# A change to a kernel

A Trainium2 kernel in raw Bass. Each change is traced through the code before it is run; then its result is given, and at the end why.

## The inputs

From the reference program:

~~~python
kernel_name = 'mk_conv_attn_hybrid_d4_conv_nhwc768_r4_4a4d87'
~~~

The reference program's inputs, by name, type and shape:

~~~text
x: float32 [4, 16, 16, 192]
L0_conv_ln1_w: float32 [192]
L0_conv_ln1_b: float32 [192]
L0_conv_qkv_w: float32 [192, 576]
L0_conv_qkv_b: float32 [576]
L0_conv_proj_w: float32 [192, 192]
L0_conv_proj_b: float32 [192]
L0_conv_rel_pos_h: float32 [27, 16]
L0_conv_rel_pos_w: float32 [27, 16]
L0_conv_ln2_w: float32 [192]
L0_conv_ln2_b: float32 [192]
L0_conv_fc1_w: float32 [192, 768]
L0_conv_fc1_b: float32 [768]
L0_conv_fc2_w: float32 [768, 192]
L0_conv_fc2_b: float32 [192]
L1_conv_w_qkv: float32 [192, 576]
L1_conv_b_qkv: float32 [576]
L1_conv_rel_pos_h: float32 [63, 16]
L1_conv_rel_pos_w: float32 [63, 16]
L1_conv_w_proj: float32 [192, 192]
L1_conv_b_proj: float32 [192]
L2_attn_wq: float32 [192, 192]
L2_attn_bq: float32 [192]
L2_attn_wk: float32 [192, 192]
L2_attn_bk: float32 [192]
L2_attn_wv: float32 [192, 192]
L2_attn_bv: float32 [192]
L2_attn_wo: float32 [192, 192]
L2_attn_bo: float32 [192]
L2_ffn_norm1_w: float32 [192]
L2_ffn_w_qkv: float32 [192, 288]
L2_ffn_w_out: float32 [192, 192]
L2_ffn_norm2_w: float32 [192]
L2_ffn_w_router: float32 [192, 16]
L2_ffn_w_gate_up: float32 [16, 192, 768]
L2_ffn_w_down: float32 [16, 384, 192]
L3_attn_w_q: float32 [192, 192]
L3_attn_w_k: float32 [192, 192]
L3_attn_w_v: float32 [192, 192]
L3_attn_w_o: float32 [192, 192]
L3_attn_w_ln1: float32 [192]
L3_attn_w_ln2: float32 [192]
L3_attn_w_ffn_w1: float32 [768, 192]
L3_attn_w_ffn_w2: float32 [192, 768]
L3_attn_w_ffn_w3: float32 [768, 192]
L3_ffn_Wg_s: float32 [1, 192, 384]
L3_ffn_Wu_s: float32 [1, 192, 384]
L3_ffn_Wd_s: float32 [1, 384, 192]
L3_ffn_Wg_r: float32 [8, 192, 384]
L3_ffn_Wu_r: float32 [8, 192, 384]
L3_ffn_Wd_r: float32 [8, 384, 192]
L3_ffn_W_router: float32 [192, 8]
L3_ffn_expert_bias: float32 [8]
~~~

## The kernel

This version passes the check below. Parts that the changes do not touch are left out, as marked.

~~~python
import math
from contextlib import ExitStack, contextmanager
import concourse.bass as bass
from concourse import mybir
F32 = mybir.dt.float32
BF16 = mybir.dt.bfloat16
I32 = mybir.dt.int32
U32 = mybir.dt.uint32
ALU = mybir.AluOpType
ACT = mybir.ActivationFunctionType
AX = mybir.AxisListType
IMAGES, SIDE, C = 4, 16, 192
TOKENS = SIDE * SIDE
P = 128
# ... lines 15 to 18 left out
HEADS, HD = 12, 16
CH = C // 2
VW = HD + 1
WS = 14
WN = WS * WS
WINDOWS = 4
# ... lines 25 to 28 left out
MAX_ROW = 48
# ... lines 30 to 34 left out
SHARED_FIRST = TILES // 2
WINDOW_BOX = [(0, 14, 0, 14), (0, 14, 14, 2), (14, 2, 0, 14), (14, 2, 14, 2)]
WINDOW_AT = [0, 196, 224, 252]
# ... lines 38 to 41 left out
        self.eng, self.sem, self.n = eng, sem, 0
# ... lines 43 to 56 left out
    def sem(name):
        sems.append(nc.alloc_semaphore(name=unique(names, name)))
        return sems[-1]
# ... lines 60 to 80 left out
    for _ in range(3):
# ... lines 82 to 91 left out
    for _ in rsqrt_steps(nc, chain, y, src, v, a, eps):
        pass
    chain.wait()
def normalise_steps(nc, chain, s, dst, src, eps, centre, inner=None, tiles=(0, PT)):
# ... lines 96 to 130 left out
def normalise(nc, chain, s, dst, src, eps, centre, inner=None, tiles=(0, PT)):
    for _ in normalise_steps(nc, chain, s, dst, src, eps, centre, inner, tiles):
# ... lines 133 to 136 left out
def turn_second_image(nc, pe, banks, src, ident, turned, normed):
    for c in range(2):
        for t in range(2):
            nc.tensor.transpose(banks[0:CH, c, t * P:(t + 1) * P], src[:, t, c * CH:(c + 1) * CH], ident[:, :])
    pe.wait_ge(normed, 1)
    for c in range(2):
        for t in range(2, PT):
            ins = nc.tensor.transpose(banks[0:CH, c, t * P:(t + 1) * P], src[:, t, c * CH:(c + 1) * CH], ident[:, :])
        ins.then_inc(turned, 1)
def turn_tiles(nc, banks, src, ident, turned, pe=None, tile_ready=None):
    for c in range(2):
        for t in range(PT):
            if c == 0 and tile_ready is not None:
                pe.wait_ge(tile_ready, t + 1)
            ins = nc.tensor.transpose(banks[0:CH, c, t * P:(t + 1) * P], src[:, t, c * CH:(c + 1) * CH], ident[:, :])
        ins.then_inc(turned, 1)
def dense(nc, out, lhs, rhs, n_rows=(CH, CH), pe=None, chunk_ready=None):
    for k, rows in enumerate(n_rows):
        if chunk_ready is not None:
            pe.wait_ge(chunk_ready, k + 1)
        ins = nc.tensor.matmul(out, lhs(k, rows), rhs(k, rows), start=(k == 0), stop=(k == 1))
# ... lines 158 to 165 left out
def first_loads(nc, env, d, w, blob):
    with stage(nc, env.names) as (block, sem):
        loaded, cast, cleared = sem("loaded"), sem("cast"), sem("cleared")
        @block.sync
        def _(sp):
            sp.dma_start(env.X[:], d["x"]).then_inc(loaded, 16)
            sp.dma_start(blob[:], d["small"]).then_inc(loaded, 16)
            for dst, src in w.loads[2:]:
                sp.dma_start(dst, src).then_inc(w.loaded, 16)
            sp.wait_ge(loaded, 32)
        @block.scalar
        def _(act):
            for dst, src in w.loads[0:2]:
                nc.scalar.dma_start(dst, src).then_inc(w.loaded, 16)
        @block.vector
        def _(dve):
            nc.vector.memset(env.banks[:, :, :].rearrange("p a b -> p (a b)"), 0.0).then_inc(cleared, 1)
            nc.vector.memset(env.ones[:, :], 1.0).then_inc(cleared, 1)
            nc.vector.memset(env.zeros[:, :], 0.0).then_inc(cleared, 1)
            nc.vector.memset(env.ones16[:, :], 1.0).then_inc(cleared, 1)
            dve.wait_ge(loaded, 32)
            nc.vector.tensor_copy(env.ident16[:, :], env.ident[:, :]).then_inc(cast, 1)
            nc.vector.tensor_copy(env.mask16[:, :, :], env.mask[:, None, :].to_broadcast([P, 2, P])).then_inc(cast, 1)
            nc.vector.tensor_scalar(env.above16[:, :], env.mask[:, :], 0.0, None, ALU.is_lt).then_inc(cast, 1)
            dve.wait_ge(cast, 3)
            dve.wait_ge(cleared, 4)
def relative_setup(nc, env, w, windows):
    with stage(nc, env.names) as (block, sem):
        loaded, win_made, steps, filled = w.loaded, sem("win_made"), sem("steps"), sem("filled")
        @block.sync
        def _(sp):
            start_loads(sp, w)
            for later in w.prefetch:
                for dst, src in later.loads:
                    sp.dma_start(dst, src).then_inc(later.loaded, 16)
            if not windows:
                sp.dma_start(env.slots_in.rearrange("(t p) c -> p t c", p=P),
                             env.zeros[:, None, :].to_broadcast([P, SLOT_TILES, C])).then_inc(env.slots_zeroed, 16)
            if not windows:
                sp.wait_ge(loaded, 16 * len(w.loads))
        @block.gpsimd
        def _(pool):
            chain = Chain(pool, filled)
# ... lines 209 to 214 stand in the diff
        if windows:
            @block.scalar
            def _(act):
                act.wait_ge(loaded, 16 * len(w.loads))
                for g in range(6):
                    nc.scalar.activation(w.K[:, g, 1, :], w.hot[:, :], ACT.Identity, bias=w.kpad[:, g:g + 1])
        if not windows:
            @block.tensor
            def _(pe):
                pe.wait_ge(loaded, 16 * len(w.loads))
                for n in range(2):
                    ins = nc.tensor.matmul(env.banks[0:CH, n, 0:TOKENS], w.rel[:, n, :], w.shrink[:, :],
                                           start=True, stop=True)
                ins.then_inc(win_made, 1)
        @block.vector
        def _(dve):
            chain = Chain(dve, steps)
            if windows:
                normalise(nc, chain, env.ahead_s, env.ahead, env.X[:, 0:PT, :], 1e-5, True)
# ... lines 234 to 246 left out
            if windows:
                for g in range(6):
                    chain.free(nc.vector.tensor_scalar(w.K[:, g, 0, :], w.hot[:, :], w.kpad[:, g:g + 1], None,
                                                       ALU.add))
            chain.wait()
def relative_project(nc, env, w, ip, windows):
    R, banks, ident = env.R, env.banks, env.ident
    n_vjobs = 8 if windows else PT
    with stage(nc, env.names) as (block, sem):
        steps = sem("steps")
        turned, xT_ready = sem("turned"), sem("xT_ready")
# ... lines 258 to 261 left out
        def queries_out(copy, g):
            bank, q = banks[:, (2 + n_vjobs + g) % 4, :], w.Q[:, g, :]
# ... lines 264 to 271 left out
        def _(dve):
            chain = Chain(dve, steps)
            if not windows:
                nc.vector.tensor_copy(R[:, :, :], env.X[:, span(ip * PT, PT), :]).then_inc(copied, 1)
                for c in range(2):
                    dve.wait_ge(turned, c + 1)
# ... lines 278 to 284 left out
                chain(nc.vector.tensor_tensor(w.gmv[:, :, 1], w.gmv[:, :, 1], w.ga[:, :], ALU.add))
# ... lines 286 to 293 left out
            for g in range(6):
                dve.wait_ge(k_done, g + 1)
                src = banks[:, 4 + g % 4, :]
                if windows:
                    for n, (h0, nh, w0, nw) in enumerate(WINDOW_BOX):
                        real = src.rearrange("p (m a b) -> p m a b", m=PAIR, b=SIDE)[:, :, h0:h0 + nh, w0:w0 + nw]
                        dst = w.K[:, g, :, n * WN:(n + 1) * WN].rearrange("p m (a b) -> p m a b", b=WS)[:, :, 0:nh, 0:nw]
                        hot = w.hot[:, n * WN:(n + 1) * WN].rearrange("p (a b) -> p a b", b=WS)[:, None, 0:nh, 0:nw]
# ... lines 302 to 312 left out
        def _(act):
            load_function(nc, env, ACT.Identity)
            for c in range(2):
                act.wait_ge(turned, c + 1)
# ... lines 317 to 344 left out
        if windows:
            @block.gpsimd
            def _(pool):
                nc.gpsimd.tensor_copy(R[:, :, :], env.X[:, span(ip * PT, PT), :]).then_inc(copied, 1)
                pool.wait_ge(copied, 1)
                chain = Chain(pool, xw_steps)
                pool.wait_ge(xT_ready, 2)
                for c in range(2):
                    for n, (h0, nh, w0, nw) in enumerate(WINDOW_BOX):
                        for m in range(PAIR):
                            src = w.xT[0:CH, c, m * TOKENS:(m + 1) * TOKENS].rearrange("p (a b) -> p a b", b=SIDE)
                            dst = w.xw[0:CH, c, m, n * WN:(n + 1) * WN].rearrange("p (a b) -> p a b", b=WS)
                            chain(nc.gpsimd.tensor_copy(dst[:, 0:nh, 0:nw], src[:, h0:h0 + nh, w0:w0 + nw]))
                pool.sem_inc(xw_ready, 1)
        @block.tensor
        def _(pe):
            if not windows:
                pe.wait_ge(copied, 1)
            turn_tiles(nc, banks, env.ahead if windows else R, ident, turned)
# ... lines 364 to 376 left out
            def values(j):
# ... lines 378 to 383 left out
                else:
                    for n in range(2):
                        m, at = divmod((2 * j + n) * 98, WINDOWS * WN)
                        ins = dense(nc, banks[0:98, a % 4, n * C:(n + 1) * C], lambda k, r: w.xw[0:r, k, m, at:at + 98],
                                    lambda k, r: w.wv[0:r, k, :], BIASED)
                ins.then_inc(a_done, 1)
            def relative(g):
# ... lines 391 to 397 left out
                row, c = 32 * (g % 3), g // 3
                q = w.qT[row:row + 32, c, :].rearrange("p (m a b) -> p m a b", m=PAIR, b=SIDE)
                o = banks[:, a % 4, :].rearrange("p (m a b) -> p m a b", m=PAIR, b=SIDE)
                for r in range(SIDE):
                    for s in range(2):
                        nc.tensor.matmul(o[64 * s:64 * s + 32, :, r, :], w.bd[row:row + 32, 0, r, s, :], q[:, :, r, :],
                                         start=True, stop=True)
                        ins = nc.tensor.matmul(o[64 * s + 32:64 * s + 64, :, :, r], w.bd[row:row + 32, 1, r, s, :],
# ... lines 406 to 413 left out
            for j in range(n_vjobs):
                values(j)
            for g in range(6):
                relative(g)
def attend_relative(nc, env, w, ip, windows):
# ... lines 419 to 431 stand in the diff
        def key_columns(n):
            if not windows:
                return [(0, TOKENS, 0, 0), (0, TOKENS, P, TOKENS)]
            if n == 0:
                return [(0, WN, 0, 0), (0, WN, 98, WN)]
            nq = WINDOW_BOX[n][1] * WINDOW_BOX[n][3]
            return [(WINDOW_AT[n], nq, n * WN + 98 * c, 2 * WN + 60 * c + WINDOW_AT[n] - WN) for c in range(2)]
        window_list = range(WINDOWS) if windows else range(1)
# ... lines 440 to 446 stand in the diff
            return 7 if m == 0 else 2 + t
        OUT_BANK = (7, 2)
        @block.tensor
        def _(pe):
            def scores(u):
                m, g = divmod(u, HP)
                q, k = w.Q[:, g, m * TOKENS:(m + 1) * TOKENS], w.K[:, g, m, :]
                if u >= (1 if windows else 2):
                    pe.wait_ge(max_ready, u if windows else u - 1)
                for t in range(2):
                    for hh in range(2):
                        r = slice(64 * hh, 64 * hh + 64)
                        ins = nc.tensor.matmul(banks[0:ck, s_banks(u) + hh, t * keys:(t + 1) * keys],
                                               q[r, t * ck:(t + 1) * ck], k[r, 0:keys], start=True, stop=True)
                if windows:
                    for n in range(1, WINDOWS):
                        nq = WINDOW_BOX[n][1] * WINDOW_BOX[n][3]
                        for hh in range(2):
                            r = slice(64 * hh, 64 * hh + 64)
                            ins = nc.tensor.matmul(banks[32 * (n - 1):32 * (n - 1) + nq, 2 + hh, 0:WN],
# ... lines 467 to 486 stand in the diff
                    for q0, nq, k0, at in key_columns(n):
                        for hh in range(2):
                            r = slice(64 * hh, 64 * hh + 64)
                            ins = nc.tensor.matmul(banks[0:ck, st_banks(u) + hh, at:at + nq], k[r, k0:k0 + ck],
                                                   q[r, q0:q0 + nq], start=True, stop=True)
                ins.then_inc(st_ready, 1)
            def weigh(G):
                m, g = divmod(G, 3)
# ... lines 495 to 497 left out
                for n in window_list:
                    for c, (q0, nq, k0, at) in enumerate(key_columns(n)):
                        for j in range(4):
                            u, h = 2 * G + j // 2, 4 * g + j
                            v = w.V[0:98, m * 8 + n * 2 + c, h, :] if windows else w.V[:, m * 2 + c, h, :]
                            ins = nc.tensor.matmul(banks[32 * j:32 * j + VW, 6, q0:q0 + nq], v,
                                                   w.PT[0:ck, u % 3, j % 2, at:at + nq], start=(c == 0), stop=(c == 1))
                ins.then_inc(pv_done, 1)
            def turn_outputs(m, t):
                pe.wait_ge(O_out, 3 * m + 3)
                if m == 0:
                    pe.wait_ge(misc_read, misc.index(("OM", t)))
                for g in range(3):
                    ins = nc.tensor.transpose(banks[:, om_bank(m, t), g * P:(g + 1) * P],
                                              w.Os[:, m, g, t * P:(t + 1) * P], ident[:, :])
                ins.then_inc(om_turned, 1)
            def turn_normed(m):
                pe.wait_ge(normed, 2 * m + 2)
                pe.wait_ge(misc_read, misc.index(("OT", m)))
                for t in range(2):
                    for c in range(2):
                        ins = nc.tensor.transpose(banks[0:CH, 7, c * TOKENS + t * P:c * TOKENS + (t + 1) * P],
                                                  w.On[:, t, c * CH:(c + 1) * CH], ident[:, :])
                ins.then_inc(o_turned, 1)
            def project(m):
                pe.wait_ge(OT_ready, m + 1)
                for t in range(2):
                    cols = slice(m * TOKENS + t * P, m * TOKENS + (t + 1) * P)
# ... lines 526 to 537 stand in the diff
                    weigh((s - LAG) // 2 - 1)
                first = s - (HP + LAG + 1)
                if first in (0, 1):
                    turn_outputs(0, first)
                if first == 2:
# ... lines 543 to 550 left out
        def _(act):
            load_function(nc, env, ACT.Exp)
            def exponent(u):
# ... lines 554 to 556 left out
                at = st_banks(u)
                nc.scalar.activation(w.PT[0:ck, u % 3, :, :], banks[0:ck, at:at + 2, :], ACT.Exp).then_inc(exp_ready, 1)
            def outputs(G):
                m, g = divmod(G, 3)
                act.wait_ge(pv_done, G + 1)
                nc.scalar.activation(w.Os[:, m, g, :], banks[:, 6, 0:TOKENS], ACT.Copy).then_inc(O_out, 1)
            def turned_back(m):
                act.wait_ge(o_turned, m + 1)
                src = banks[0:CH, 7, :].rearrange("p (c q) -> p c q", c=2)
                dst = w.OT[0:CH, :, m * TOKENS:(m + 1) * TOKENS]
# ... lines 567 to 574 left out
                if m == 0:
                    act.wait_ge(OT_ready, 1)
                    act.sem_inc(misc_read, 1)
            for s in range(LAG, U + LAG + 1):
                if s < U + LAG:
                    exponent(s - LAG)
                if s - LAG >= 2 and (s - LAG) % 2 == 0:
                    outputs((s - LAG) // 2 - 1)
# ... lines 583 to 597 stand in the diff
            other = env.X[:, span((1 - ip) * PT, PT), :]
            ahead = iter(())
            if windows == (ip == 0):
                ahead = normalise_steps(nc, chain, env.ahead_s, env.ahead, other, 1e-5, True)
# ... lines 602 to 631 stand in the diff
                dve.wait_ge(om_turned, 2 * m + t + 1)
                if m == 1:
                    dve.wait_ge(o_turned, 1)
                chain(nc.vector.reciprocal(w.rsum[:, t, :], OM[:, :, HD]))
                nc.vector.tensor_tensor(w.On[:, t, :].rearrange("p (h d) -> p h d", d=HD), OM[:, :, 0:HD],
                                        w.rsum[:, t, :, None].to_broadcast([P, HEADS, HD]), ALU.mult).then_inc(normed, 1)
                if m == 0:
                    dve.wait_ge(normed, t + 1)
                    dve.sem_inc(misc_read, 1)
            def residual(m):
                dve.wait_ge(projected, m + 1)
                r = R[:, 2 * m:2 * m + 2, :] if windows else env.X[:, span(ip * PT + 2 * m, 2), :]
                nc.vector.tensor_tensor(r, r, banks[:, OUT_BANK[m], 0:2 * C].rearrange("p (t c) -> p t c", c=C),
                                        ALU.add).then_inc(added, 1)
                dve.wait_ge(added, m + 1)
                if m == 0:
                    dve.sem_inc(misc_read, 1)
# ... lines 649 to 656 stand in the diff
                if first == 3:
                    residual(0)
                    if windows:
                        behind = normalise_steps(nc, chain, env.s, env.xn, R, 1e-5, True, tiles=(0, 2))
                for _ in range(0 if s < 2 else 3):
# ... lines 662 to 671 left out
class Layout:
# ... lines 673 to 677 left out
    def rows(self, t):
        return P if self.kind != "windows" else (98, 98, 68)[t]
    def width(self, t):
        return {"windows": WN, "full": TOKENS, "causal": (t + 1) * P}[self.kind]
# ... lines 682 to 697 left out
    def q(self, m, t, h, window):
        q = self.w.Q[0:self.rows_in, h, :]
        if self.kind != "windows":
            return self.tokens(q, m, t, window)
        at = m * TOKENS + (98 * t if window == 0 else WINDOW_AT[window])
        return q[:, at:at + (98 if window == 0 else WINDOW_BOX[window][1] * WINDOW_BOX[window][3])]
    def k(self, m, t, h, window):
# ... lines 705 to 709 left out
        return self.w.K[:, g, m, window * WN:(window + 1) * WN]
# ... lines 711 to 714 left out
def attend(nc, env, w, kind, ip, inner, into_x, behind_eps=None, behind_centre=False):
    R, banks, ident = env.R, env.banks, env.ident
    lay = Layout(kind, w)
    HP = HEADS // 2
    units = [(m, t, hp) for m in range(PAIR) for t in range(lay.tiles) for hp in range(HP)]
    U = len(units)
    ck = lay.chunk()
    with stage(nc, env.names) as (block, sem):
        scores_ready, max_ready, exp_ready = sem("scores_ready"), sem("max_ready"), sem("exp_ready")
        turned, copied, pv_done = sem("turned"), sem("copied"), sem("pv_done")
# ... lines 725 to 727 left out
        def ends_tile(u):
            return u // HP if 0 <= u < U and u % HP == HP - 1 else None
        def ends_image(u):
            return u // (HP * lay.tiles) if 0 <= u < U and (u + 1) % (HP * lay.tiles) == 0 else None
# ... lines 732 to 737 left out
        OM = banks[:, 7, 0:3 * P].rearrange("p (h d) -> p h d", d=32)
        @block.tensor
        def _(pe):
            for s in range(U + 10):
                if s < U:
# ... lines 743 to 752 left out
                    if kind != "causal":
                        ins.then_inc(scores_ready, 1)
# ... lines 755 to 770 left out
                if s < U and kind == "causal":
                    t = units[s][1]
                    nc.tensor.matmul(S(s)[:, :, t * P:(t + 1) * P], env.ident16[:, :], env.mask16[:, :, :],
                                     start=False, stop=True, skip_group_check=True).then_inc(scores_ready, 1)
                u = s - 2
                if 0 <= u < U:
                    m, t, hp = units[u]
                    rows = lay.rows(t)
# ... lines 779 to 785 left out
                    ins.then_inc(turned, 1)
                tile = ends_tile(s - 6)
                if tile is not None:
                    m, t, _ = units[s - 6]
                    rows = lay.rows(t)
# ... lines 791 to 800 left out
                if tile is not None:
                    m, t, _ = units[s - 8]
                    rows = lay.rows(t)
# ... lines 804 to 817 left out
        def _(act):
            load_function(nc, env, ACT.Exp)
            for s in range(U + 10):
                if s < U:
                    _, t, _ = units[s]
                    rows = lay.rows(t)
                    act.wait_ge(max_ready, s + 1)
                    if s >= 3:
                        act.wait_ge(turned, s - 2)
# ... lines 827 to 832 left out
                if tile is not None:
                    _, t, _ = units[s - 5]
                    rows = lay.rows(t)
# ... lines 836 to 838 left out
                    nc.scalar.activation(w.Os[:, tile % 2, :, 0:rows], O(tile)[:, :, 0:rows], ACT.Copy).then_inc(O_out, 1)
# ... lines 840 to 852 left out
        def _(dve):
# ... lines 854 to 858 left out
            for s in range(U + 10):
                if s < U:
                    _, t, _ = units[s]
                    rows = lay.rows(t)
                    dve.wait_ge(scores_ready, s + 1)
                    if s >= 4:
                        dve.wait_ge(exp_ready, s - 3)
                    nc.vector.tensor_reduce(w.nmax[0:rows, s % 4, :], S(s)[0:rows, :, 0:lay.width(t)], AX.X, ALU.max,
                                            negate=True).then_inc(max_ready, 1)
                u = s - 2
                if 0 <= u < U:
                    _, t, _ = units[u]
                    rows, n = lay.rows(t), 2 * lay.chunks(t)
                    dve.wait_ge(turned, u + 1)
                    if u >= 4:
                        dve.wait_ge(pv_done, u // 2 - 1)
                    nc.vector.tensor_copy(w.PT[0:ck, u % 4, 0:n, 0:rows], PTb(u)[0:ck, 0:n, 0:rows]).then_inc(copied, 1)
                tile = ends_tile(s - 7)
                if tile is not None:
                    _, t, _ = units[s - 7]
                    rows = lay.rows(t)
# ... lines 880 to 891 left out
                if m is not None:
                    dve.wait_ge(projected, m + 1)
                    r = env.X[:, span(ip * PT + 2 * m, 2), :] if into_x else R[:, 2 * m:2 * m + 2, :]
                    nc.vector.tensor_tensor(r, r, banks[:, 7, 0:2 * C].rearrange("p (t c) -> p t c", c=C),
                                            ALU.add).then_inc(added, 1)
# ... lines 897 to 912 left out
def causal_project(nc, env, w, ip, base_ln, rope, late_loads=(), late_loaded=None):
    R, xn, banks, ident = env.R, env.xn, env.banks, env.ident
# ... lines 915 to 919 left out
    with stage(nc, env.names) as (block, sem):
        steps = sem("steps")
        normed, turned, xT_ready = sem("normed"), sem("turned"), sem("xT_ready")
# ... lines 923 to 929 left out
            def _(sp):
                for dst, src in late_loads:
                    sp.dma_start(dst, src).then_inc(late_loaded, 16)
# ... lines 933 to 965 left out
            def _(pool):
                nc.gpsimd.tensor_copy(R[:, :, :], env.ahead[:, :, :]).then_inc(copied, 1)
                pool.wait_ge(copied, 1)
        @block.scalar
        def _(act):
            for c in range(2):
                act.wait_ge(turned, c + 1)
# ... lines 973 to 991 left out
        def _(pe):
            if base_ln:
                turn_tiles(nc, banks, xn, ident, turned, pe, normed)
            else:
                turn_tiles(nc, banks, env.ahead, ident, turned)
            def values():
                for t in range(PT):
                    ins = dense(nc, banks[:, t // 2, t % 2 * NKV * HD:(t % 2 + 1) * NKV * HD],
                                lambda k, r: w.xT[0:r, k, t * P:(t + 1) * P], lambda k, r: w.wv[0:r, k, 0:NKV * HD], w.in_rows)
                    if t % 2 == 1:
                        ins.then_inc(v_done, 1)
            for i, (n, c, sw) in enumerate(products):
                if i == 2 * per:
                    values()
                if i >= 6:
                    pe.wait_ge(bank_read, i - 5)
                at = ((n * per + sw) * 2 + c) * CH
                dense(nc, bank(i), lambda k, r: w.wqk[0:r, k, at:at + CH], lambda k, r: w.xT[0:r, k, :],
                      w.in_rows, pe, xT_ready if i == 0 else None).then_inc(product_done, 1)
def causal_setup(nc, env, w, before=None):
# ... lines 1012 to 1016 left out
        def _(sp):
            if before is not None:
                for q in range(TILES // 2):
                    sp.wait_ge(gathered[q], 64)
            start_loads(sp, w)
            sp.wait_ge(w.loaded, 16 * len(w.loads))
        @block.gpsimd
        def _(pool):
            if before is not None:
                gather(nc, env, before, gathered)
            chain = Chain(pool, filled)
            chain(nc.gpsimd.memset(w.V[:, :, :, HD:VW], 1.0))
            chain(nc.gpsimd.memset(w.xT[CH:CH + 1, 1, :], 1.0))
            chain(nc.gpsimd.memset(w.OT[CH:CH + 1, 1, :], 1.0))
            if w.tile_expert is not None:
                chain(nc.gpsimd.memset(w.route_xT[CH:CH + 1, 1, :], 1.0))
                for lo, hi in shared_tiles(8):
                    chain(nc.gpsimd.memset(w.tile_expert[:, lo:hi], 8))
        if before is not None:
            @block.vector
            def _(dve):
                chain = Chain(dve, steps)
                for q in range(TILES // 2):
                    combine(nc, dve, chain, env, before, gathered, q)
                    if 2 * q + 2 == PT:
                        normalise(nc, chain, env.ahead_s, env.ahead, env.X[:, 0:PT, :], 1e-5, True, 1e-5)
def feed_forward(nc, env, w, ip, gated):
    R, xn, banks, ident = env.R, env.xn, env.banks, env.ident
    NF = FF // P
    with stage(nc, env.names) as (block, sem):
        steps = sem("steps")
        normed, turned, xT_ready = sem("normed"), sem("turned"), sem("xT_ready")
        up_done, act_done, h_ready, out_done = sem("up_done"), sem("act_done"), sem("h_ready"), sem("out_done")
        @block.vector
        def _(dve):
            chain = Chain(dve, steps)
            normalise(nc, chain, env.s, xn, R, 1e-5, not gated, tiles=(2, PT))
            dve.sem_inc(normed, 1)
            if gated:
                for f in range(NF):
                    dve.wait_ge(act_done, f + 1)
                    nc.vector.tensor_tensor(w.hT[:, f, :], w.sg[:, f % 2, :], banks[:, 2 + f % 2, :],
                                            ALU.mult).then_inc(h_ready, 1)
            for t in range(PT):
                dve.wait_ge(out_done, t + 1)
                chain.free(nc.vector.tensor_tensor(R[:, t, :], R[:, t, :], banks[:, 4 + t, 0:C], ALU.add))
            chain.wait()
            store_residual(nc, chain, env, ip, gated)
        @block.scalar
        def _(act):
            load_function(nc, env, ACT.Silu if gated else ACT.Gelu)
            act.wait_ge(w.ffn_loaded, 16 * len(w.ffn_loads))
            for c in range(2):
                act.wait_ge(turned, c + 1)
                nc.scalar.activation(w.xT[0:CH, c, :], banks[0:CH, c, :], ACT.Identity, scale=w.fnw[:, c:c + 1],
                                     bias=0.0 if gated else w.fnb[:, c:c + 1]).then_inc(xT_ready, 1)
            for f in range(NF):
                act.wait_ge(up_done, f + 1)
                if gated:
                    if f >= 2:
                        act.wait_ge(h_ready, f - 1)
                    nc.scalar.activation(w.sg[:, f % 2, :], banks[:, f % 2, :], ACT.Silu).then_inc(act_done, 1)
                else:
                    nc.scalar.activation(w.hT[:, f, :], banks[:, f % 4, :], ACT.Gelu).then_inc(h_ready, 1)
# ... lines 1081 to 1106 left out
def route(nc, env, w, ip, first):
    R, xn, banks, ident, E = env.R, env.xn, env.banks, env.ident, w.experts
    with stage(nc, env.names) as (block, sem):
        steps = sem("steps")
        normed, turned, xT_ready, kept = sem("normed"), sem("turned"), sem("xT_ready"), sem("kept")
# ... lines 1112 to 1139 left out
        def _(pool):
            pool.wait_ge(normed, 1)
            nc.gpsimd.tensor_copy(w.M[:, span(ip * PT, PT), :], xn[:, :, :]).then_inc(kept, 1)
            pool.wait_ge(kept, 1)
        @block.scalar
        def _(act):
            load_function(nc, env, ACT.Exp)
            for c in range(2):
                act.wait_ge(turned, c + 1)
                nc.scalar.activation(w.xT[0:CH, c, :], banks[0:CH, c, :],
                                     ACT.Identity if first else ACT.Copy,
                                     scale=w.nw2[:, c:c + 1] if first else 1.0).then_inc(xT_ready, 1)
            act.wait_ge(margin_ready, 1)
            nc.scalar.activation(w.margin[:, :], w.margin[:, :], ACT.Exp).then_inc(exp_done, 1)
        @block.tensor
        def _(pe):
            if first:
                turn_second_image(nc, pe, banks, xn, ident, turned, normed)
            else:
                pe.wait_ge(normed, 1)
                turn_tiles(nc, banks, xn, ident, turned)
            for t in range(PT):
                ins = dense(nc, banks[:, 2, t * E:(t + 1) * E], lambda k, r: w.xT[0:r, k, t * P:(t + 1) * P],
                            lambda k, r: w.wr[0:r, k, :], w.r_rows, pe, xT_ready if t == 0 else None)
            ins.then_inc(logits_done, 1)
# ... lines 1165 to 1173 left out
def sort_tokens(nc, env, w):
    banks, E = env.banks, w.experts
    with stage(nc, env.names) as (block, sem):
# ... lines 1177 to 1179 left out
        def _(dve):
# ... lines 1181 to 1198 left out
            at = SHARED_FIRST if w.shared else 0
# ... lines 1200 to 1213 left out
        def _(pe):
            pe.wait_ge(picked, 1)
            hit = w.hit16[:, :, :].rearrange("p a e -> p (a e)")
            nc.tensor.matmul(banks[:, 0, 0:PICKS * E], env.above16[:, :], hit, start=True, stop=True)
            nc.tensor.matmul(banks[:, 1, 0:PICKS * E], env.ones16[:, :], hit, start=True, stop=True).then_inc(counted, 1)
        if not w.shared:
            @block.gpsimd
            def _(pool):
                pool.wait_ge(env.slots_zeroed, 16)
                pool.wait_ge(slots_ready, 1)
                scatter(nc, env, w, scattered)
                pool.wait_ge(scattered, 16 * PICKS)
        @block.sync
        def _(sp):
            for dst, src in w.last_loads:
                sp.dma_start(dst, src).then_inc(w.experts_loaded, 16)
            for dst, src in w.next_loads:
                sp.dma_start(dst, src).then_inc(w.next_loaded, 16)
            if w.shared:
                sp.wait_ge(env.slots_zeroed, 16)
                for (lo, hi), t in zip(shared_tiles(E), (0, SHARED_FIRST)):
                    dst = env.slots_in[lo * P:hi * P, :].rearrange("(t p) c -> p t c", p=P)
                    sp.dma_start(dst, w.M[:, t:t + hi - lo, :]).then_inc(shared_in, 16)
                sp.wait_ge(shared_in, 32)
# ... lines 1238 to 1272 left out
def experts(nc, env, w):
    banks, ident, E = env.banks, env.ident, w.experts
    NF = EF // P
    with stage(nc, env.names) as (block, sem):
# ... lines 1277 to 1284 left out
        def _(sp):
            def rows(dram, i):
                r = slice(i * P, (i + 1) * P) if isinstance(i, int) else bass.ds(i * P, P)
                return dram[r, :]
            def load(i, par, half):
                if w.shared and isinstance(i, int) and i == SHARED_FIRST:
                    sp.wait_ge(scattered, 16 * PICKS)
                sp.wait_ge(x_turned, i + 1)
                sp.dma_start(w.xin[:, par, :], rows(env.slots_in, i)).then_inc(x_loaded[par], 16)
            def store(i, par, half):
                sp.wait_ge(y_out, i + 2)
                sp.dma_start(rows(env.slots_out, i), w.y[:, par, :]).then_inc(y_stored[par], 16)
            pipeline(sp, SLOT_TILES, ((load, 0), (store, 5)))
            sp.wait_ge(y_stored[0], 16 * ((SLOT_TILES + 1) // 2))
            sp.wait_ge(y_stored[1], 16 * (SLOT_TILES // 2))
            if w.shared:
                for (lo, hi), t in zip(shared_tiles(E), (0, SHARED_FIRST)):
                    src = env.slots_out[lo * P:hi * P, :].rearrange("(t p) c -> p t c", p=P)
                    sp.dma_start(w.shared_y[:, t:t + hi - lo, :], src).then_inc(shared_out, 16)
        @block.tensor
        def _(pe):
            def expert_of(i):
                at = slice(i, i + 1) if isinstance(i, int) else bass.ds(i, 1)
# ... lines 1308 to 1370 left out
        def _(dve):
            def hidden(i, par, half):
                dve.wait_ge(silu_done, i + 1)
                dve.wait_ge(h_turned, i + 1)
                nc.vector.tensor_tensor(w.h[:, par, :], w.sg[:, par, :], banks[:, 3 + 2 * par, 0:EF],
                                        ALU.mult).then_inc(h_done, 1)
            def h_evacuate(i, par, half):
                dve.wait_ge(h_turned, i + 3)
                dve.wait_ge(down_done, i + 1)
                nc.vector.tensor_copy(w.ehT[:, par, :, :].rearrange("p f t -> p (f t)"),
                                      banks[:, 6, 0:NF * P]).then_inc(hT_out, 1)
            dve.sem_inc(h_done, 2)
            dve.sem_inc(hT_out, 1)
            pipeline(dve, SLOT_TILES, ((hidden, 1), (h_evacuate, 2)))
            chain = Chain(dve, summed)
            if w.shared:
                for q in range(TILES // 2):
                    combine(nc, dve, chain, env, w, gathered, q)
                dve.wait_ge(shared_out, 32)
                chain(nc.vector.tensor_tensor(env.X[:, :, :], env.X[:, :, :], w.shared_y[:, :, :], ALU.add))
        @block.gpsimd
        def _(pool):
            if w.shared:
                scatter(nc, env, w, scattered)
                done = SHARED_FIRST + SORTED_TILES[E]
                pool.wait_ge(y_stored[0], 16 * ((done + 1) // 2))
                pool.wait_ge(y_stored[1], 16 * (done // 2))
                gather(nc, env, w, gathered)
class Env:
    pass
SMALL = (("ident", P, (P,)), ("mask", P, (P,)), ("iota", P, (SLOT_TILES + 1,)), ("qslot", CH, (2, HD)), ("odd", CH, (2,)),
# ... lines 1402 to 1408 left out
    return sum(math.prod(dims) for _, _, dims in BLOBS[name])
def blob_views(blob, name):
    views, at = {}, 0
    for part, rows, dims in BLOBS[name]:
        width = math.prod(dims)
        v = blob[0:rows, at:at + width]
        views[part] = v if len(dims) == 1 else v.rearrange("p (a b) -> p a b", a=dims[0])
        at += width
    return views
def _blob(np, a, name):
    blob = np.zeros((P, blob_width(name)), np.float32)
    at = 0
    for name, rows, dims in BLOBS[name]:
        width = math.prod(dims)
        blob[0:rows, at:at + width] = a[name].reshape(rows, width)
        at += width
    return blob
def build(nc, d, out):
# ... lines 1427 to 1430 left out
        def sb(name, shape, dt=F32):
            return stack.enter_context(nc.sbuf_tensor(unique(env.names, name), shape, dt))
        return sb
    with ctx:
        sb = allocator(ctx)
        env.banks = ctx.enter_context(nc.psum_tensor("banks", [P, 8, BANK], F32))
        env.X, env.R, env.xn = sb("X", [P, TILES, C]), sb("R", [P, PT, C]), sb("xn", [P, PT, C])
        blob = sb("small", [P, blob_width("small")])
        env.small = blob_views(blob, "small")
        env.ident, env.mask, env.iota = env.small["ident"], env.small["mask"], env.small["iota"]
# ... lines 1441 to 1444 left out
        env.slots_in = nc.dram_tensor("slots_in", (SLOT_TILES * P, C), F32, kind="Internal").ap()
        env.slots_out = nc.dram_tensor("slots_out", (SLOT_TILES * P, C), F32, kind="Internal").ap()
        env.slots_zeroed = nc.alloc_semaphore(name="slots_zeroed")
        env.s, env.ahead_s, env.ahead = Scratch(sb), Scratch(sb), sb("ahead", [P, PT, C])
        def relative_buffers(w, sb):
# ... lines 1450 to 1456 stand in the diff
            w.work = sb("work", [P, 6 * TOKENS + 16 * P])
            w.Pr = w.work[:, 0:6 * TOKENS].rearrange("p (u h k) -> p u h k", u=3, h=2)
            w.PT = w.work[:, 6 * TOKENS:].rearrange("p (u s q) -> p u s q", u=4, q=P)
            w.hT = w.work[:, 0:FF // P * PN].rearrange("p (f n) -> p f n", n=PN)
            w.nmax, w.rsum = sb("nmax", [P, 4, 2]), sb("rsum", [P, 2, HEADS])
            w.Os = sb("Os", [P, 2, 3, P])
            w.On, w.OT, w.xT = sb("On", [P, 2, C]), sb("OT", [CH + 1, 2, PN]), sb("xT", [CH + 1, 2, PN])
# ... lines 1464 to 1476 left out
        def relative_weights(w, load, layer, windows):
            weights = load("weights", [CH + 1, 2, 3 * C + 6 * P], layer + "_weights", bias=True)
            w.wq, w.wk, w.wv, w.wo = side_by_side(weights, (C, 6 * P, C, C))
            w.hot = load("hot", [P, WINDOWS * WN if windows else TOKENS], layer + "_hot")
# ... lines 1481 to 1506 left out
        for layer, windows in (("L0", True), ("L1", False)):
            with ExitStack() as stack:
# ... lines 1509 to 1518 left out
                w.Q = sb("Q", [P, HEADS // 2, PN])
                w.in_rows = w.out_rows = BIASED
                w.kv_heads = HEADS
                if windows:
# ... lines 1523 to 1528 left out
                    w.K, w.V = sb("K", [P, 6, PAIR, WINDOWS * WN]), sb("V", [98, 8 * PAIR, HEADS, VW])
                    w.xw = sb("xw", [CH + 1, 2, PAIR, WINDOWS * WN])
# ... lines 1531 to 1563 left out
                    w.Q = sb("Q", [CH, HEADS, PN])
# ... lines 1565 to 1616 left out
        with stage(nc, env.names) as (block, sem):
            written = sem("written")
            @block.sync
            def _(sp):
                sp.dma_start(out, env.X[:]).then_inc(written, 16)
                sp.wait_ge(written, 16)
# ... lines 1623 to 1646 left out
    x.logits, x.margin, x.g0, x.g1 = sb("logits", [P, PT, n]), sb("margin", [P, PT]), sb("g0", [P, PT]), sb("g1", [P, PT])
# ... lines 1648 to 1685 left out
def _shrink(np, n_in, n_out):
    inv = np.float32(n_in) / np.float32(n_out)
    at = (np.arange(n_out, dtype=np.float32) + np.float32(0.5)) * inv - np.float32(0.5)
# ... lines 1689 to 1691 left out
def _constants(np):
# ... lines 1693 to 1708 left out
    at = np.arange(SIDE)[:, None] - np.arange(SIDE)[None, :] + SIDE - 1
# ... lines 1710 to 1717 left out
def _lay_out(np, i):
# ... lines 1719 to 1727 left out
    row = np.arange(SIDE) % WS
    at = row[:, None] - np.arange(WS)[None, :] + WS - 1
# ... lines 1730 to 1764 left out
        for part, _, _ in parts:
            del a[part]
    return {k: np.ascontiguousarray(v) for k, v in a.items()}
def kernel(**inputs):
# ... lines 1769 to 1773 left out
    dram = {k: nc.dram_tensor("in_" + k, v.shape, F32, kind="ExternalInput").ap() for k, v in arrays.items()}
# ... lines 1775 to 1779 left out
~~~

## The check

Each version is built for the chip and then run in the instruction-level simulator with its race detector on. The run must end, and the outputs must be finite and agree with the reference within bounds. A version can fail by a data race, a semaphore race, a deadlock, NaN or inf, wrong values, a read of memory that it has not written, or a refusal by the build. The simulator fills memory that was never written with NaN and refuses most reads of bytes that still belong to an earlier tile.

## Change 1, to the kernel above

~~~diff
--- before.py
+++ after.py
@@ -209,6 +209,7 @@
             chain(nc.gpsimd.memset(w.V[:, :, :, HD:VW], 1.0))
             chain(nc.gpsimd.memset(w.xT[CH:CH + 1, 1, :], 1.0))
             chain(nc.gpsimd.memset(w.OT[CH:CH + 1, 1, :], 1.0))
+            chain(nc.gpsimd.memset(w.nmax[:, :, :, :], 0.0))
             if windows:
                 chain(nc.gpsimd.memset(w.xw[0:CH, :, :, :], 0.0))
                 chain(nc.gpsimd.memset(w.xw[CH:CH + 1, 1, :, :], 1.0))
@@ -419,13 +420,12 @@
     R, banks, ident = env.R, env.banks, env.ident
     HP = HEADS // 2
     U = PAIR * HP
-    LAG = 5
+    LAG = 3
     ck = 98 if windows else P
     tile_rows = (98, 98, 68) if windows else (P, P)
     keys = WN if windows else TOKENS
     with stage(nc, env.names) as (block, sem):
-        scores_ready, max_ready, max_turned, NT_out = sem("scores_ready"), sem("max_ready"), sem("max_turned"), sem("NT_out")
-        max_in = [sem(f"max_in_{b}") for b in range(U // 3)]
+        scores_ready, max_ready, max_turned, max_in = sem("scores_ready"), sem("max_ready"), sem("max_turned"), sem("max_in")
         st_ready, exp_ready, pv_done, O_out = sem("st_ready"), sem("exp_ready"), sem("pv_done"), sem("O_out")
         om_turned, normed, o_turned, OT_ready = sem("om_turned"), sem("normed"), sem("o_turned"), sem("OT_ready")
         projected, added, steps, misc_read = sem("projected"), sem("added"), sem("steps"), sem("misc_read")
@@ -440,7 +440,7 @@
         def s_banks(u):
             return 0 if windows else 2 * (u % 2)
         def st_banks(u):
-            return 0 if u >= U - 4 and u % 2 == 0 else 4
+            return 0 if u >= U - 2 and u % 2 == 0 else 4
         def st_before(u):
             return [v for v in range(u) if st_banks(v) == st_banks(u)][-1:]
         def om_bank(m, t):
@@ -467,20 +467,18 @@
                                                    q[r, WINDOW_AT[n]:WINDOW_AT[n] + nq], k[r, n * WN:(n + 1) * WN],
                                                    start=True, stop=True)
                 ins.then_inc(scores_ready, 1)
-            def turn_max(b):
-                pe.wait_ge(max_ready, 3 * b + 3)
-                pe.wait_ge(misc_read, misc.index(("NT", b)))
+            def turn_max(u):
+                pe.wait_ge(max_ready, u + 1)
+                pe.wait_ge(misc_read, misc.index(("max", u)))
                 at = 0
                 for t, rows in enumerate(tile_rows):
-                    ins = nc.tensor.transpose(banks[0:6, 7, at:at + rows],
-                                              w.nmax[0:rows, b % 2, t, :, :].rearrange("p s g -> p (s g)"),
-                                              ident[0:rows, 0:rows])
+                    ins = nc.tensor.transpose(banks[:, 7, at:at + rows], w.nmax[0:rows, u % 2, t, :], ident[0:rows, 0:rows])
                     at += rows
                 ins.then_inc(max_turned, 1)
             def scores_turned(u):
                 m, g = divmod(u, HP)
                 q, k = w.Q[:, g, m * TOKENS:(m + 1) * TOKENS], w.K[:, g, m, :]
-                pe.wait_ge(max_in[u // 3], 32)
+                pe.wait_ge(max_in, u + 1)
                 for v in st_before(u):
                     pe.wait_ge(exp_ready, v + 1)
                 for n in window_list:
@@ -526,12 +524,13 @@
                     ins = dense(nc, banks[:, OUT_BANK[m], t * C:(t + 1) * C], lambda k, r: w.OT[0:r, k, cols],
                                 lambda k, r: w.wo[0:r, k, :], w.out_rows)
                 ins.then_inc(projected, 1)
-            misc = [("NT", 0), ("NT", 1), ("NT", 2), ("NT", 3), ("OM", 0), ("OM", 1), ("OT", 0), ("out", 0), ("OT", 1)]
+            misc = [("max", u) for u in range(10)] + [("OM", 0), ("max", 10), ("OM", 1), ("max", 11),
+                                                      ("OT", 0), ("out", 0), ("OT", 1)]
             for s in range(U + LAG + 1):
                 if s < U:
                     scores(s)
-                if s % 3 == 0 and 3 <= s <= U:
-                    turn_max(s // 3 - 1)
+                if 1 <= s <= U:
+                    turn_max(s - 1)
                 if LAG <= s < U + LAG:
                     scores_turned(s - LAG)
                 if s - LAG >= 2 and (s - LAG) % 2 == 0:
@@ -583,15 +582,6 @@
                 if s == HP + LAG + 1 + 2:
                     turned_back(0)
             turned_back(1)
-        @block.sync
-        def _(sp):
-            for b in range(U // 3):
-                m, g0 = divmod(3 * b, HP)
-                sp.wait_ge(NT_out, b + 1)
-                for hh in range(2):
-                    row = 64 * hh + MAX_ROW
-                    sp.dma_start(w.Q[row:row + 1, g0:g0 + 3, m * TOKENS:(m + 1) * TOKENS],
-                                 w.NT[3 * hh:3 * hh + 3, b % 2, :]).then_inc(max_in[b], 16)
         @block.vector
         def _(dve):
             chain = Chain(dve, steps)
@@ -602,30 +592,32 @@
             behind = iter(())
             def maxima(u):
                 m, g = divmod(u, HP)
-                b, at = u // 3, s_banks(u)
+                at = s_banks(u)
                 dve.wait_ge(scores_ready, u + 1)
-                if u % 3 == 0 and b >= 2:
-                    dve.wait_ge(max_turned, b - 1)
-                out = w.nmax[0:ck, b % 2, 0:2, :, g % 3].rearrange("p t s -> p s t")
+                if u >= 2:
+                    dve.wait_ge(max_turned, u - 1)
+                rows_of_max = slice(MAX_ROW, P, 64)
+                out = w.nmax[0:ck, u % 2, 0:2, rows_of_max].rearrange("p t s -> p s t")
                 ins = nc.vector.tensor_reduce(
                     out, banks[0:ck, at:at + 2, 0:2 * keys].rearrange("p s (t k) -> p s t k", t=2), AX.X, ALU.max, negate=True)
                 if windows:
-                    ins = nc.vector.tensor_reduce(w.nmax[0:68, b % 2, 2, :, g % 3], banks[0:68, 2:4, 0:WN], AX.X, ALU.max,
+                    ins = nc.vector.tensor_reduce(w.nmax[0:68, u % 2, 2, rows_of_max], banks[0:68, 2:4, 0:WN], AX.X, ALU.max,
                                                   negate=True)
                 ins.then_inc(max_ready, 1)
-            def turned_maxima(b):
-                dve.wait_ge(max_turned, b + 1)
-                if b >= 2:
-                    dve.wait_ge(max_in[b - 2], 32)
+            def turned_maxima(u):
+                m, g = divmod(u, HP)
+                q, turned = w.Q[:, g, m * TOKENS:(m + 1) * TOKENS], banks[:, 7, :]
+                dve.wait_ge(max_turned, u + 1)
                 if windows:
-                    nc.vector.tensor_copy(w.NT[:, b % 2, 0:WN], banks[0:6, 7, 0:WN])
-                    nc.vector.tensor_copy(w.NT[:, b % 2, WN:WN + 56].rearrange("p (n q) -> p n q", n=2),
-                                          banks[0:6, 7, WN:WN + 64].rearrange("p (n q) -> p n q", n=2)[:, :, 0:28])
-                    ins = nc.vector.tensor_copy(w.NT[:, b % 2, WN + 56:TOKENS], banks[0:6, 7, WN + 64:WN + 68])
+                    nc.vector.tensor_tensor(q[:, 0:WN], q[:, 0:WN], turned[:, 0:WN], ALU.add)
+                    pair = q[:, WN:WN + 56].rearrange("p (n q) -> p n q", n=2)
+                    nc.vector.tensor_tensor(pair, pair, turned[:, WN:WN + 64].rearrange("p (n q) -> p n q", n=2)[:, :, 0:28],
+                                            ALU.add)
+                    ins = nc.vector.tensor_tensor(q[:, WN + 56:], q[:, WN + 56:], turned[:, WN + 64:WN + 68], ALU.add)
                 else:
-                    ins = nc.vector.tensor_copy(w.NT[:, b % 2, :], banks[0:6, 7, 0:TOKENS])
-                ins.then_inc(NT_out, 1)
-                dve.wait_ge(NT_out, b + 1)
+                    ins = nc.vector.tensor_tensor(q, q, turned[:, 0:TOKENS], ALU.add)
+                ins.then_inc(max_in, 1)
+                dve.wait_ge(max_in, u + 1)
                 dve.sem_inc(misc_read, 1)
             def divide(m, t):
                 OM = banks[:, om_bank(m, t), 0:3 * P].rearrange("p (h d) -> p h d", d=32)
@@ -649,8 +641,8 @@
             for s in range(U + LAG + 1):
                 if s < U:
                     maxima(s)
-                if s % 3 == 0 and 3 <= s <= U:
-                    turned_maxima(s // 3 - 1)
+                if 1 <= s <= U:
+                    turned_maxima(s - 1)
                 first = s - (HP + LAG + 1)
                 if first in (0, 1):
                     divide(0, first)
@@ -1450,7 +1442,7 @@
             w.work = sb("work", [P, 3 * 2 * BANK])
             w.PT = w.work[:, :].rearrange("p (u h n) -> p u h n", u=3, h=2)
             w.hT = w.work[:, 0:FF // P * PN].rearrange("p (f n) -> p f n", n=PN)
-            w.nmax, w.NT = sb("nmax", [P, 2, 3, 2, 3]), sb("NT", [6, 2, TOKENS])
+            w.nmax = sb("nmax", [P, 2, 3, P])
             w.rsum, w.Os = sb("rsum", [P, 2, HEADS]), sb("Os", [P, PAIR, 3, TOKENS])
             w.On, w.OT, w.xT = sb("On", [P, 2, C]), sb("OT", [CH + 1, 2, PN]), sb("xT", [CH + 1, 2, PN])
         def attention_buffers(w, sb):
~~~

### Trace

1. The hunks in order.
 - Setup: a Pool memset of all of `w.nmax` to 0.0.
 - `LAG` goes from 5 to 3. `NT_out` goes, and `max_in` becomes one semaphore instead of four.
 - `st_banks` uses bank 0 from U-2 instead of U-4.
 - `turn_max(u)` runs per unit and transposes 128 columns into bank 7. `scores_turned` waits on `max_in` u+1.
 - `misc` gets 17 entries, and `turn_max` runs at s=1..12.
 - The SP block of row DMAs into `w.Q` goes.
 - `maxima` writes columns 48 and 112 of `nmax`. `turned_maxima(u)` adds bank 7 into `w.Q`.
 - Buffers: `nmax` becomes [P,2,3,128] and `NT` goes.

2. Zeroing of `nmax`. The transpose reads `w.nmax[0:rows, u % 2, t, :]`, which is 128 columns, while `maxima` writes only `slice(MAX_ROW, P, 64)`, columns 48 and 112. Who writes the other 126? The added memset covers every partition, slot, t and column. It is an SBUF write from Pool, which is legal. It goes through `chain(...)`; the body of Chain is left out. `relative_setup` also has `chain.free(...)` and `chain.wait()` apart, so the bare `chain(...)` is likely the waiting form. The attention stage is a later `stage`. No printed line writes those 126 columns afterwards, so they stay zero for both slots and every `ip`.

3. Shapes of `maxima`. `out` is [ck, s=2, t=2] with steps 64 and 128. The input `p s t k` reduced over k gives p, s, t, which matches. For windows the third tile gives [68, 2] from banks 2:4. Rows 28..31 and 60..63 of those banks hold no score, yet are reduced; the banks were memset at the start, so the bytes are written, and those columns are skipped later. The transpose takes [rows, 128] to [128, rows] in bank 7. The columns end at 98+98+68=264 of 512, inside one bank.

4. Shapes of `turned_maxima`. For windows, q columns 0:196 take bank columns 0:196. Columns 196:252 take two runs of 28 from offsets 196 and 228, which match banks rows 0 and 32 of the third tile. Columns 252:256 take 260:264, which match rows 64..67. All 256 columns are covered once. Each `tensor_tensor` has one PSUM input and one SBUF input, so the one-PSUM-input limit on the Trainium skill's PSUM page is kept.

5. Does adding, where the DMA overwrote, change the values? Let row 48 of Q hold c per query when `scores(u)` runs. The raw scores include c times K's row 48, as does the maximum m'. The old row became -m'. The new row becomes c-m'. With K's row 48 equal to one on every key, padding keys included, which the old scheme needed too, both shift a query's scores by a per-query constant, and the softmax is unchanged. The new sum is at most zero whatever c is, so exp does not overflow. The other rows gain the transposed zeros. The question closes without the left-out weight layout.

6. Order on Q. `turned_maxima(u)` writes Q[:, g, m] after `max_turned` ≥ u+1. That follows `max_ready` u+1, which follows `scores_ready` u+1, so the PE reads of `scores(u)` are finished. `scores_turned(u)` waits for `max_in` ≥ u+1. Other units use other (g, m) columns. The two earlier adds per unit carry no increment of their own, but touch disjoint columns. The Trainium skill's PSUM page has the Vector queue as strict FIFO, and the increment sits on the last add.

7. Reuse of `nmax` slots. `maxima(u)` for u≥2 waits for `max_turned` ≥ u-1, so unit u-2 has been transposed. At u=2 it waits for 1, and at u=11 for 10. Each matches the slot u % 2.

8. Bank 7 sequence, U=12, HP=6. PE runs `turn_max(0)` at s=1 and so on to `turn_max(9)` at s=10. `first`=s-10, so OM0 follows at s=10. At s=11 come `turn_max(10)` and OM1, at s=12 `turn_max(11)` and OT0, and at s=13 the output projection of image 0. Indices in `misc`: max0..9 are 0..9, OM0 10, max10 11, OM1 12, max11 13, OT0 14, out0 15, OT1 16. DVE increments in the order max0..9, divide(0,0) (s=10), max10, divide(0,1) (s=11), max11 (s=12). ACT adds the 15th after its read, then `residual(0)` the 16th. The counts agree with every `misc.index` wait. ACT's increment needs the OT0 transpose, which waited for 14, so it cannot stand in for an earlier DVE one.

9. Could the loops deadlock? At s=1 PE does `scores(1)` (for windows `max_ready` 1 from DVE s=0), then `turn_max(0)`; DVE does `maxima(1)`, then waits for `max_turned` 1. At s=10 PE does `scores(10)` (`max_ready` 9 or 10), `turn_max(9)` (`misc_read` 9 from DVE s=9), `scores_turned(7)`, then OM0, needing `O_out` 3. `weigh(2)` ran at s=9 and ACT's `outputs(2)` follows in its s=9. DVE meanwhile does `maxima(10)`, `turned_maxima(9)` and `divide(0,0)`, all fed by PE s=10. At s=12 PE's `turn_normed(0)` needs `normed` 2 and 14 increments, from DVE s=11 and s=12. ACT's `turned_back(0)` is at s=12 as well. At s=13 `project(0)` feeds `residual(0)`. At s=15 `weigh(5)` ends the run. Every wait looks back.

10. Banks of `scores_turned`. Only u=10 uses banks 0 and 1, at s=13. The last `scores(11)` was at s=11, and `turn_max(11)` at s=12 waited for `max_ready` 12, so both score halves had been read, windows or not. u=11 uses bank 4 after `exp_ready` 10, since `st_before(11)` gives 9. With LAG=3, u=8 falls at s=11, next to live scores, and it now stays in bank 4. The OM banks 2 and 3 of image 1 come after the loop.

11. Slots of `w.PT` are u % 3. `weigh` and `exponent` both move with LAG, so their relative order is unchanged; the wait lines 554 to 556 are left out. `ahead` gets 3 steps in 14 trips instead of 16. The drain after the loop is in left-out lines, and nothing printed ties it to the trip count. With the SP block go the waits on `NT_out` and the DMA increments. All readers printed use the new `max_in`.

12. Space: `nmax` goes from 144 to 3072 bytes, and `NT` frees 2048, so growth is 880 bytes per partition. The total cannot be formed, but the growth is small.

13. The riskiest new access is the wide transpose of `nmax` followed by the in-place add into Q. The full memset, the `max_turned` wait and the `max_in` wait close it. Bank 7 is held by the reordered `misc` list, which agrees with both loops. What remains open is only unprinted lines, such as the draining of `ahead`. The forecast is a pass.

Verdict before the run: it passes the check (chance of passing: 90 in 100).

### Result

The version passed the check. It also gave the right result on a Trainium2 chip.

## Why change 1 passed

A near version failed with a data race:

~~~text
PsumBankConflict: PSUM bank conflict (core 0): DVE READ(banks) and the earlier PE WRITE(banks) both use PSUM bank 0, partitions 0-31, and nothing orders them: the earlier instruction is PE instruction #829 and engine DVE is only synchronized with PE instructions through #817.
Prior Instruction I-1290 :  PE Matmult out=[dt.float32@banks_set+420:[[4096, 98], [1, 28]]] in=[dt.float32@Q_set+1504:[[3072, 64], [1, 28]], dt.float32@K_set+4312:[[9408, 64], [1, 98]]] start_tensor_calc=True stop_tensor_calc=True tile_size=(64, 128) tile_position=(0, 0) 
[cut]
~~~

From that version to this one:

~~~diff
--- before.py
+++ after.py
@@ -441,5 +441,5 @@
             return 0 if windows else 2 * (u % 2)
         def st_banks(u):
-            return 0 if u >= U - 4 and u % 2 == 0 else 4
+            return 0 if u >= U - 2 and u % 2 == 0 else 4
         def st_before(u):
             return [v for v in range(u) if st_banks(v) == st_banks(u)][-1:]
~~~

The weak spot is the windowed layer, where `s_banks` returns 0 for every unit, so each unit's first score tiles lie in banks 0 and 1. `scores_turned` may borrow those banks only after the last `maxima` has read them. With `LAG = 3`, u=10 runs at s=13. `turn_max(11)` at s=12 has already waited for `max_ready` 12, so `maxima(11)` is finished. `u >= U - 2` admits only u=10.

With `U - 4`, u=8 also took bank 0, at s=11, after `scores(11)` and `turn_max(10)`. The waits before it reach `max_ready` 11, `misc_read` 11 and `max_in` 9, none of which needs `maxima(11)`, so nothing holds it behind `maxima(11)`.

The message fits. Output offset 420 is 2·196+28 (n=2, c=0). Q offset 1504 is 1024+256+224 and K offset 4312 is 3136+784+392, both u=8. After #817, three transposes and eight matmuls make #829 the n=2, c=0, hh=0 matmul. So #817 is the end of `scores(11)`, and the one printed DVE read of bank 0 that waits for it is `maxima(11)`; the printed part of the message does not name it.

The deciding rule comes from the message: two engines in one bank and quadrant need an order. The PSUM page states the same hazard.

The old kernel kept `U - 4` safe with `LAG = 5`: u=8 ran at s=13, after the last batched `turn_max` at s=12.

The trace in hindsight. Step 10 decided it: it names u=8 at s=11 as falling "next to live scores" and finds it kept in bank 4, and the near run fails at a matmul of that unit. The run settles for the simulator the `misc` order in step 8 and the add into Q in step 5. Steps 2 and 11 rested on left-out lines (Chain, lines 554 to 556, the drain of `ahead`); step 10's remark that the banks of image 1's OM come after the loop did too. Step 6 took the completion of earlier adds from strict FIFO and the increment on the last add.

To carry over. When a pipeline lag shrinks, recompute at which trip each unit that borrows another stage's PSUM bank runs, and check that a wait before that trip covers the last reader of the bank.
